# A change to a kernel

A Trainium2 kernel in raw Bass. Each change is traced through the code before it is run; then its result is given, and at the end why.

## The inputs

From the reference program:

~~~python
kernel_name = 'mk_decoder_preln_d1_seqx_r4_b7de1d'
~~~

The reference program's inputs, by name, type and shape:

~~~text
x: float32 [2, 512, 1024]
ctx_4096: float32 [2, 1024, 1024]
L0_attn_W_in: float32 [4096, 1024]
L0_attn_conv_w: float32 [2048, 4]
L0_attn_conv_b: float32 [2048]
L0_attn_Wx: float32 [96, 2048]
L0_attn_dt_ln_w: float32 [64]
L0_attn_b_ln_w: float32 [16]
L0_attn_c_ln_w: float32 [16]
L0_attn_Wdt: float32 [2048, 64]
L0_attn_dt_bias: float32 [2048]
L0_attn_A: float32 [2048, 16]
L0_attn_D_param: float32 [2048]
L0_attn_W_out: float32 [1024, 2048]
L0_xattn_x1_scale: float32 [1]
L0_xattn_x1_zp: float32 [1]
L0_xattn_x2_scale: float32 [1]
L0_xattn_x2_zp: float32 [1]
L0_ffn_w_gate: float32 [2752, 1024]
L0_ffn_w_up: float32 [2752, 1024]
L0_ffn_w_down: float32 [1024, 2752]
~~~

## The kernel

This version passes the check below. Parts that the changes do not touch are left out, as marked.

~~~python
from contextlib import ExitStack
import numpy as np
import concourse.bass as bass
from concourse import mybir
F32 = mybir.dt.float32
BF16 = mybir.dt.bfloat16
ALU = mybir.AluOpType
ACT = mybir.ActivationFunctionType
AX_X = mybir.AxisListType.X
P = 128
BATCH, L, H = 2, 512, 1024
TOK = BATCH * L
KC = H // P
TT = L // P
D, N, R, TAPS = 2048, 16, 64, 4
DC = D // P
GD = 4
GROUPS = DC // GD
NG = BATCH * GROUPS
# ... lines 20 to 29 left out
C_CONVW, C_CONVB = 0, DC * TAPS
C_D, C_DTB = C_CONVB + DC, C_CONVB + 2 * DC
C_A = C_CONVB + 3 * DC
CHAN_COLS = C_A + DC * N
def mixer(nc, keep, x, wu, wg, chan, wxT, wdtT, lnw, woutT, u_dram, bt_dram, yT_dram, attn_dram):
    ctx = ExitStack()
    with ctx:
        def sb(name, shape, dt=F32):
            return ctx.enter_context(nc.sbuf_tensor(name, shape, dt))
        def sem(name):
            return ctx.enter_context(nc.semaphore(name))
        def group_rows(lo):
# ... lines 42 to 56 stand in the diff
        chan_sb = sb("chan_sb", [P, CHAN_COLS])
        wx_buf = sb("wx_buf", [P, GD, S3])
        wdt_sb = sb("wdt_sb", [R, D])
        lnw_sb = sb("lnw_sb", [P, S3])
        ssm = sb("ssm", [S3, L])
        pn = sb("pn", [P, BATCH, TT, S3])
# ... lines 63 to 76 left out
        def col(base, c):
            return chan_sb[:, base + c:base + c + 1]
        def a_col(c, n):
            return chan_sb[:, C_A + c * N + n:C_A + c * N + n + 1]
        turn = [ctx.enter_context(nc.psum_tensor(f"turn{i}", [P, 512], F32)) for i in range(2)]
        decay_bank = [ctx.enter_context(nc.psum_tensor(f"decay{i}", [P, 512], F32)) for i in range(2)]
        ln_bank = turn + decay_bank
        bank_g = ctx.enter_context(nc.psum_tensor("bank_g", [P, 512], F32))
        bank_u = ctx.enter_context(nc.psum_tensor("bank_u", [P, 512], F32))
        bank_m = ctx.enter_context(nc.psum_tensor("bank_m", [P, 512], F32))
# ... lines 87 to 93 stand in the diff
        w_in = [sem(f"w_in{i}") for i in range(2)]
# ... lines 95 to 101 stand in the diff
        yT_loaded = sem("yT_loaded")
        attn_stored = sem("attn_stored")
# ... lines 104 to 107 left out
        ln_turned = sem("ln_turned")
        ln_evac_act = sem("ln_evac_act")
        ln_evac_dve = sem("ln_evac_dve")
        w_used = sem("w_used")
        conv_start = sem("conv_start")
        conv_tap = sem("conv_tap")
        u_done = sem("u_done")
# ... lines 115 to 122 left out
        projT_done = sem("projT_done")
        dt_mm = sem("dt_mm")
        z_step = sem("z_step")
# ... lines 126 to 179 stand in the diff
        def _(sp):
            def load_w(q):
                if q >= 2:
                    sp.wait_ge(w_used, q - 1)
                src = wu[q % DC] if q < BATCH * DC else woutT[(q - BATCH * DC) % DC]
                sp.dma_start(w_ring[:, q % 2, :], src).then_inc(w_in[q % 2], 16)
            def load_wx(Gu):
                if Gu >= 1:
# ... lines 188 to 207 stand in the diff
                sp.dma_start(wg_buf[:, :, :].rearrange("p k d -> p (k d)"), wg[G % GROUPS]).then_inc(wg_in, 16)
            def store_bt(b):
                sp.wait_ge(projT_done, b + 1)
# ... lines 211 to 217 stand in the diff
            def load_yT_last():
                sp.wait_ge(dA_done, GD * N * (NG - 1))
                sp.wait_ge(du_done, GD * (NG - 1))
                sp.dma_start(delta[:, 0, :, :], yT_dram[0, TT - 1].rearrange("p (a c) t -> p a (c t)", a=4))\
                    .then_inc(yT_loaded, 16)
            def load_yT(w):
                for i in range(2):
                    sp.wait_ge(yT_stored[i], 16 * (GD * GROUPS // 2))
                if w >= 1:
                    sp.wait_ge(w_used, BATCH * DC + DC * w)
                else:
                    sp.wait_ge(gate_mm, TT * GROUPS)
# ... lines 230 to 236 left out
            def load_wout(lo, hi, part):
                sp.dma_start(keep.wout[:, lo:hi, :], woutT[lo:hi].rearrange("c p j -> p c j")).then_inc(wout_in[part], 16)
# ... lines 239 to 248 left out
            sp.dma_start(wdt_sb[:, :], wdtT).then_inc(const_in, 16)
            sp.dma_start(lnw_sb[:, :], lnw.to_broadcast([P, S3])).then_inc(const_in, 16)
            for g in range(GROUPS):
                for j in range(GD):
                    load_w(2 + GD * g + j)
                if g == 2:
# ... lines 255 to 281 stand in the diff
                        if n == 0:
                            load_yT(g - 1)
                        for q in (2 * n, 2 * n + 1):
                            load_w(BATCH * DC + DC * (g - 1) + q)
# ... lines 286 to 295 stand in the diff
                        load_yT_last()
            sp.wait_ge(gate_mm, TT * NG)
# ... lines 298 to 302 left out
            for w in range(2):
                if w == 0:
                    for i in range(2):
                        sp.wait_ge(yT_stored[i], 16 * (GD * NG // 2))
                sp.dma_start(keep.yT[:, w, :, :], yT_dram[1, w]).then_inc(yT_loaded, 16)
            for half in range(2):
                store_attn(TT - 1, half)
            for i in range(2):
                sp.wait_ge(yT_stored[i], 16 * (GD * NG // 2))
# ... lines 312 to 314 left out
        def _(pe):
            def ln_turn(i):
                pe.wait_ge(xn_done, i + 1)
                for half in range(2):
                    f = 2 * i + half
                    if f >= 4:
                        pe.wait_ge(ln_evac_dve if f % 2 else ln_evac_act, (f - 4) // 2 + 1)
                    for k in range(4):
                        last = pe.transpose(ln_bank[f % 4][:, k * P:k * P + P],
                                            x_view[i][:, (4 * half + k) * P:(4 * half + k + 1) * P], ident[:, :])
                    last.then_inc(ln_turned, 1)
            def u_part(i, lo, hi):
# ... lines 327 to 334 stand in the diff
                    if i >= 3:
# ... lines 336 to 341 stand in the diff
                if hi == KC:
                    last.then_inc(w_used, 1)
            def take_m(user):
                if m_at[user] >= 1:
                    kind, G, *j = m_users[m_at[user] - 1]
                    if kind == "ssm":
                        pe.wait_ge(ssm_added, G + 1)
# ... lines 349 to 355 stand in the diff
                pe.wait_ge(u_done, Gu + 1)
                for j in range(GD):
                    last = pe.matmul(bank_m[0:S3, :], wx_buf[:, j, :], cbuf[:, j, :], start=(j == 0), stop=(j == GD - 1))
                last.then_inc(ssm_mm, 1)
            def turn_proj(b):
                pe.wait_ge(ssm_added, GROUPS * (b + 1))
                for t in range(TT):
                    last = pe.transpose(bank_s[:, t * S3:t * S3 + S3], ssm_sum[:, t * P:t * P + P], ident[0:S3, 0:S3])
                last.then_inc(proj_turned, 1)
            def turn_proj_back(b):
                pe.wait_ge(pn_done, b + 1)
                for t in range(TT):
# ... lines 368 to 430 stand in the diff
                    q = BATCH * DC + DC * w + c
                    pe.wait_ge(w_in[q % 2], 16 * (q // 2 + 1))
                    if c == 0:
                        pe.wait_ge(yT_loaded, 16 * (w + 1))
                        pe.wait_ge(gate_evac, TT * (GROUPS + w + 1))
                        if w >= 1:
                            pe.wait_ge(wout_evac, 2 * w)
                        else:
                            pe.wait_ge(conv_tap, 3 * BATCH * DC)
                            pe.wait_ge(projT_done, BATCH)
# ... lines 441 to 444 left out
            def wout_last(lo, hi):
                for c in range(lo, hi):
                    if c == KC:
                        pe.wait_ge(yT_loaded, 16 * TT)
                        pe.wait_ge(gate_evac, TT * NG)
# ... lines 450 to 463 left out
            for i in range(TT, TOK // P):
                ln_turn(i)
            for g in range(GROUPS):
                for j in range(GD):
                    if g >= 1:
# ... lines 469 to 484 stand in the diff
                        if b == 0 and n < GD * u_steps(G):
                            per = KC // u_steps(G)
                            k = per * (n % u_steps(G))
                            u_part(DC + GD * g + n // u_steps(G), k + per * t // TT, k + per * (t + 1) // TT)
                        if b == 1 and g >= 1 and n < 8 and t % 2 == 1:
# ... lines 490 to 502 stand in the diff
            wout_last(KC, DC)
            for j in range(GD):
                turn_y(NG - 1, j)
            wout_last(0, KC)
        @block.scalar
        def _(act):
            def ln_evac(f):
                i, half = f // 2, f % 2
                act.wait_ge(ln_turned, f + 1)
                act.activation(xT[:, 4 * half:4 * half + 4, i * P:i * P + P],
                               ln_bank[f % 4][:, :].rearrange("p (k t) -> p k t", k=4), ACT.Copy)\
                    .then_inc(ln_evac_act, 1)
            def conv_first(i):
                c = i % DC
                act.wait_ge(w_used, i + 1)
                if i == 0:
                    act.wait_ge(const_in, 48)
                if i % GD == 0 and i >= GD:
                    act.wait_ge(u_stored, 16 * (i // GD))
                    act.wait_ge(ssm_mm, i // GD)
                act.activation(cbuf[:, i % GD, :], u_bank(i)[:, :], ACT.Identity, bias=col(C_CONVB, c),
                               scale=conv_w[:, c, TAPS - 1:TAPS]).then_inc(conv_start, 1)
            def load_w_after(i):
                act.dma_start(w_ring[:, i % 2, :], wu[(i + 2) % DC]).then_inc(w_in[i % 2], 16)
# ... lines 527 to 532 stand in the diff
                    act.wait_ge(dt_mm, GD * GROUPS)
                    act.wait_ge(bt_stored, 16)
                act.activation(ssm[:, :], bank_s[0:S3, :], ACT.Copy).then_inc(projT_done, 1)
            zc = [0]
            def z_link(ins):
                zc[0] += 1
                ins.then_inc(z_step, 1)
                act.wait_ge(z_step, zc[0])
            def softplus(G, j):
                i = GD * G + j
                z = delta[:, G % 2, j, :]
                act.wait_ge(dt_mm, i + 1)
                if i >= 2:
# ... lines 546 to 592 stand in the diff
                    act.wait_ge(attn_stored, 32 * w)
                for half, bank in enumerate((bank_u, bank_s)):
                    o = (o_stage if w < WOUT_BESIDE else o_last)[half]
                    act.activation(o, bank[:, :], ACT.Copy).then_inc(wout_evac, 1)
            for i in range(TT):
                ln_evac(2 * i)
            for i in range(2):
                conv_first(i)
            for i in range(TT, TOK // P):
                ln_evac(2 * i)
            for i in range(2, DC):
# ... lines 604 to 681 stand in the diff
                               pattern=[[-1, P]], channel_multiplier=1).then_inc(ident_made, 1)
            pool.memset(mhalf[:, :], -0.5).then_inc(ident_made, 1)
            pool.wait_ge(ident_made, 3)
            for b in range(BATCH):
# ... lines 686 to 691 left out
                pool.tensor_tensor(r, r, mhalf[:, :], ALU.pow).then_inc(rs_done, 1)
# ... lines 693 to 712 stand in the diff
                dve.wait_ge(x_in[i], 16)
# ... lines 714 to 718 left out
                dve.tensor_scalar(rstd[:, i:i + 1], mv[:, i, 1:2], LN_EPS, None, ALU.add).then_inc(stat, 1)
# ... lines 720 to 723 left out
            def ln_evac(f):
                i, half = f // 2, f % 2
                dve.wait_ge(ln_turned, f + 1)
                dve.tensor_copy(xT[:, 4 * half:4 * half + 4, i * P:i * P + P],
                                ln_bank[f % 4][:, :].rearrange("p (k t) -> p k t", k=4)).then_inc(ln_evac_dve, 1)
            def conv_rest(i):
                c = i % DC
                dve.wait_ge(conv_start, i + 1)
                for tap in range(1, TAPS):
                    if tap >= 2:
                        dve.wait_ge(conv_tap, 3 * i + tap - 1)
                    o = cbuf[:, i % GD, tap:L]
                    dve.scalar_tensor_tensor(o, u_bank(i)[:, 0:L - tap], conv_w[:, c, TAPS - 1 - tap:TAPS - tap], o,
                                             ALU.mult, ALU.add).then_inc(conv_tap, 1)
            def add_ssm(Gu):
                b = Gu // GROUPS
                dve.wait_ge(ssm_mm, Gu + 1)
                if Gu % GROUPS == 0:
                    ins = dve.tensor_copy(ssm_sum[:, :], bank_m[0:S3, :])
                else:
                    dve.wait_ge(ssm_added, Gu)
                    ins = dve.tensor_tensor(ssm_sum[:, :], bank_m[0:S3, :], ssm_sum[:, :], ALU.add)
                ins.then_inc(ssm_added, 1)
# ... lines 747 to 752 left out
            def mean_squares(b):
                dve.wait_ge(proj_turned, b + 1)
                v = pn[:, b, :, :]
                link(dve.tensor_copy(v, bank_s[:, 0:TT * S3].rearrange("p (t a) -> p t a", a=S3)))
                link(dve.tensor_tensor(sq, v, v, ALU.mult))
                for k, (lo, hi) in enumerate(parts):
                    link(dve.tensor_reduce(rs[:, :, k:k + 1], sq[:, :, lo:hi], AX_X, ALU.add))
                link(dve.tensor_scalar(rs[:, :, 0:1], rs[:, :, 0:1], 1.0 / R, RMS_EPS, ALU.mult, ALU.add))
                dve.tensor_scalar(rs[:, :, 1:3], rs[:, :, 1:3], 1.0 / N, RMS_EPS, ALU.mult, ALU.add)\
                    .then_inc(ms_done, 1)
            def normalise(b):
                v = pn[:, b, :, :]
                dve.wait_ge(rs_done, b + 1)
                for k, (lo, hi) in enumerate(parts):
                    ins = dve.tensor_tensor(v[:, :, lo:hi], v[:, :, lo:hi],
                                            rs[:, :, k:k + 1].to_broadcast([P, TT, hi - lo]), ALU.mult)
                    link(ins)
                dve.tensor_tensor(v, v, lnw_sb[:, :].unsqueeze(1).to_broadcast([P, TT, S3]), ALU.mult)\
                    .then_inc(pn_done, 1)
            def delta_add(G, j):
# ... lines 773 to 779 stand in the diff
                dve.wait_ge(dbu_done, q + 1)
                h = hbuf[:, s % 4, j, :]
# ... lines 782 to 796 stand in the diff
                ln_apply(i)
            for i in range(TT, TOK // P):
# ... lines 799 to 818 left out
            for G in range(NG):
                b, g = G // GROUPS, G % GROUPS
                for n in range(N):
                    s = N * G + n
                    for j in range(GD):
# ... lines 824 to 841 stand in the diff
    BESIDE = [[((TT, TT + 1), DC // 4 * i, DC // 4 * (i + 1))] for i in range(4)]
# ... lines 843 to 850 left out
    with ctx:
        def sb(name, shape, dt=F32):
            return ctx.enter_context(nc.sbuf_tensor(name, shape, dt))
        def sem(name):
            return ctx.enter_context(nc.semaphore(name))
# ... lines 856 to 985 left out
        def _(pe):
# ... lines 987 to 999 left out
            def last_shared(use, done_b, done_d):
                at = shared.index(use)
# ... lines 1002 to 1060 left out
        def _(act):
# ... lines 1062 to 1067 left out
            def correction(b):
                act.wait_ge(colsum, b + 1)
                for half in range(2):
                    act.activation(corr[:, b, half * 512:half * 512 + 512], bank_p[half][:, :], ACT.Identity,
                                   bias=c_(KRR), scale=c_(NR1)).then_inc(corr_done, 1)
# ... lines 1073 to 1133 left out
        def _(dve):
# ... lines 1135 to 1153 left out
            def stage_a(i):
                dve.wait_ge(x_load[i % XR], 16 * (i // XR + 1))
                tile = i
                if tile < FIRST:
                    dve.wait_ge(attn_load, 16 * (tile + 1))
                    ins = dve.tensor_tensor(xr[:, i % XR, :], xr[:, i % XR, :], attn[:, :], ALU.add)
                else:
                    dve.wait_ge(out_mm, tile - FIRST + 1)
                    for half in range(2):
                        o = xr[:, i % XR, half * 512:half * 512 + 512]
                        ins = dve.tensor_tensor(o, bank_o[(tile - FIRST) % 2][half][:, :], o, ALU.add)
# ... lines 1165 to 1251 left out
def feed_forward(nc, keep, w_gate, w_up, w_down, x2_dram, out):
# ... lines 1253 to 1257 left out
    with ctx:
        def sb(name, shape, dt=F32):
            return ctx.enter_context(nc.sbuf_tensor(name, shape, dt))
        def sem(name):
            return ctx.enter_context(nc.semaphore(name))
# ... lines 1263 to 1288 left out
        bank = [ctx.enter_context(nc.psum_tensor(f"bank{i}", [P, 512], F32)) for i in range(8)]
# ... lines 1290 to 1304 left out
        gate_mm = sem("gate2_mm")
# ... lines 1306 to 1393 left out
        def _(pe):
            def turn(key):
# ... lines 1396 to 1548 left out
        def _(dve):
# ... lines 1550 to 1569 left out
            def scale_products(c, b):
                r = rows(c)
                sx = keep.sx[0:r, b * L:b * L + L]
# ... lines 1573 to 1662 left out
        self.sx = sx
        self.am, self.sw, self.iw = (rows[:, i, :, :] for i in range(3))
        self.ident = ident
def program(nc, x, wu, wg, chan, wxT, wdtT, lnw, woutT, context, scales, w_gate, w_up, w_down, out):
    def scratch(name, shape):
        return nc.dram_tensor(name, shape, F32, kind="Internal").ap()
    u_dram = scratch("u_scratch", (NG, P, GD * L))
    bt_dram = scratch("bt_scratch", (BATCH, N, L))
# ... lines 1671 to 1673 left out
    with nc.sbuf_tensor("wout", [P, DC, H], F32) as wout, nc.sbuf_tensor("codes", [P, KC * TOK // 2], F32) as codes, \
            nc.sbuf_tensor("sx", [P, TOK], F32) as sx, nc.sbuf_tensor("ident", [P, P], F32) as ident, \
            nc.sbuf_tensor("row_scales", [P, 3, 2, OC], F32) as rows:
        keep = Keep(wout, codes, sx, ident, rows)
# ... lines 1678 to 1712 left out
~~~

## The check

Each version is built for the chip and then run in the instruction-level simulator with its race detector on. The run must end, and the outputs must be finite and agree with the reference within bounds. A version can fail by a data race, a semaphore race, a deadlock, NaN or inf, wrong values, a read of memory that it has not written, or a refusal by the build. The simulator fills memory that was never written with NaN and refuses most reads of bytes that still belong to an earlier tile.

## Change 1, to the kernel above

~~~diff
--- before.py
+++ after.py
@@ -42,15 +42,16 @@
             return keep.wout[:, lo:lo + 2, :].rearrange("p a (c t) -> p (a c) t", t=L)
         xT = keep.wout[:, 0:KC, :]
         cbuf = group_rows(KC)
-        ubuf = group_rows(KC + 2)
+        ubuf = [group_rows(KC + 2), sb("ubuf1", [P, GD, L])]
         w_ring = keep.wout[:, KC + 4:KC + 6, :]
         du = [group_rows(KC + 6), sb("du", [P, GD, L])]
         delta = sb("delta", [P, 2, GD, L])
         soft = sb("soft", [P, 2, L])
-        b_row = keep.sx[:, :].rearrange("p (i t) -> p i t", i=2)
+        b_more = sb("b_more", [P, 2, L])
+        b_row = [keep.sx[:, 0:L], keep.sx[:, L:2 * L], b_more[:, 0, :], b_more[:, 1, :]]
         hbuf = sb("hbuf", [P, 4, GD, L])
         acc = sb("acc", [P, 2, TT, GD * P])
-        gbuf = sb("gbuf", [P, TT, GD * P])
+        gbuf = sb("gbuf", [P, GD, L])
         wg_buf = keep.codes_space[:, :].rearrange("p (k d) -> p k d", k=KC)
         y_out = sb("y_out", [P, 2, L])
         ident = keep.ident
@@ -87,7 +88,12 @@
         bank_s = ctx.enter_context(nc.psum_tensor("bank_s", [P, 512], F32))
         def u_bank(i):
             return (bank_u, bank_s, bank_g)[i % 3] if i < DC else (bank_u, bank_s)[i % 2]
-        gate_bank = (bank_g, bank_u)
+        def gate_bank(G, j):
+            return bank_g if j % 2 == 0 else bank_u if G in (0, GROUPS - 1) else bank_s
+        def dt_bank(G, j):
+            if G == 0:
+                return (bank_m, turn[0], turn[1], bank_s)[j]
+            return bank_s if G == GROUPS and j % 2 else bank_m
         x_in = [sem(f"x_in{i}") for i in range(TOK // P)]
         const_in = sem("const_in")
         wout_in = [sem(f"wout_in{i}") for i in range(3)]
@@ -95,7 +101,7 @@
         wg_in = sem("wg_in")
         wx_in = sem("wx_in")
         u_in = sem("u_in")
-        b_in = [sem(f"b_in{i}") for i in range(2)]
+        b_in = [sem(f"b_in{i}") for i in range(4)]
         u_stored = sem("u_stored")
         bt_stored = sem("bt_stored")
         yT_stored = [sem(f"yT_stored{i}") for i in range(2)]
@@ -126,54 +132,53 @@
         soft_done = sem("soft_done")
         delta_done = sem("delta_done")
         du_done = sem("du_done")
-        ud_done = sem("ud_done")
         dA_done = sem("dA_done")
         dbu_done = sem("dbu_done")
         scan_done = sem("scan_done")
         turned = sem("turned")
-        acc_init = sem("acc_init")
         mac_done = sem("mac_done")
         gate_mm = sem("gate_mm")
         gate_evac = sem("gate_evac")
         gate_silu = sem("gate_silu")
         y_done = sem("y_done")
         y_turned = sem("y_turned")
-        y_evac = sem("y_evac")
+        y_sum = sem("y_sum")
         wout_evac = sem("wout_evac")
         block = ctx.enter_context(nc.Block())
         STEPS = NG * N
-        DT_AT = (8, 9, 10, 11)
-        G3_DT = (9, 10, 11, 12)
-        MS_AT, RMS_AT, NORM_AT = 7, 8, 8
+        MS_AT, RMS_AT, NORM_AT = 8, 8, 9
         EARLY_GATE = 2
         WOUT_BESIDE = GROUPS - 1
         def u_steps(G):
             return 1 if G == GROUPS - 1 else 2
+        def u_chunk_ready(G, n):
+            done = n - 1 - u_steps(G)
+            if G < GROUPS and done >= 0 and done % u_steps(G) == 0 and done // u_steps(G) < GD:
+                return done // u_steps(G)
+            return None
         def gate_range(G, n):
             first = EARLY_GATE * KC if G == 0 else 0
             lo, per = (9, 3) if G == 0 else (5, 3) if G == GROUPS - 1 else (8, 4)
             return tuple(min(max(first + per * (n + d - lo), first), TT * KC) for d in (0, 1))
         def delta_chunks(G, n):
-            at = G3_DT if G == GROUPS - 1 else DT_AT
+            at = (9, 9, 10, 10) if G == GROUPS - 1 else (6, 7, 8, 9)
             return [j for j in range(GD) if at[j] == n and G + 1 < NG]
         def gate_copies(G, n):
-            at = (-1, -1, 12, 15) if G == 0 else (8, 11, 13, 15) if G == GROUPS - 1 else (10, 12, 14, 15)
-            return [t for t in range(TT) if at[t] == n]
+            at = (-1, -1, 13, 15) if G == 0 else (9, 12, 14, 16) if G == GROUPS - 1 else (11, 13, 15, 16)
+            return [j for j in range(GD) if at[j] == n]
         def bank_turn(G, m, tt):
-            return (N + 1) * TT * G + TT * m + tt + 1
+            return N * TT * G + TT * m + tt + 1
         def mac(s, tt):
             return TT * s + tt + 1
         m_users = []
         for c in range(GROUPS):
             m_users.append(("ssm", c))
-        m_users += [("dt", 0, j) for j in range(GD)]
+        m_users += [("dt", 0, 0)]
         for G in range(NG):
             y_users = [("y", G - 1, j) for j in range(GD)] if G >= 1 else []
-            dt_users = [("dt", G + 1, j) for j in range(GD)] if G + 1 < NG else []
-            if G == GROUPS - 1:
-                m_users += y_users[:2] + [("ssm", GROUPS + G)] + y_users[2:] + dt_users
-            else:
-                m_users += y_users + dt_users + ([("ssm", GROUPS + G)] if G < GROUPS else [])
+            dt_users = [("dt", G + 1, j) for j in range(GD) if dt_bank(G + 1, j) is bank_m] if G + 1 < NG else []
+            ssm_users = [("ssm", GROUPS + G)] if G < GROUPS else []
+            m_users += y_users + (ssm_users + dt_users if G == GROUPS - 1 else dt_users + ssm_users)
         m_users += [("y", NG - 1, j) for j in range(GD)]
         m_at = {u: i for i, u in enumerate(m_users)}
         @block.sync
@@ -188,20 +193,17 @@
                     sp.wait_ge(ssm_mm, Gu)
                 sp.dma_start(wx_buf[:, :, :], wxT[:, GD * (Gu % GROUPS):GD * (Gu % GROUPS) + GD, :])\
                     .then_inc(wx_in, 16)
-            def store_u(Gu):
-                sp.wait_ge(u_done, Gu + 1)
-                sp.dma_start(u_dram[Gu], cbuf[:, :, :].rearrange("p j t -> p (j t)")).then_inc(u_stored, 16)
             def load_u(G):
                 sp.wait_ge(u_stored, 16 * (G + 1))
-                if G >= 1:
-                    sp.wait_ge(turned, bank_turn(G - 1, 0, TT - 1))
-                sp.dma_start(ubuf[:, :, :].rearrange("p j t -> p (j t)"), u_dram[G]).then_inc(u_in, 16)
+                if G >= 2:
+                    sp.wait_ge(y_sum, GD * (G - 1))
+                sp.dma_start(ubuf[G % 2][:, :, :].rearrange("p j t -> p (j t)"), u_dram[G]).then_inc(u_in, 16)
             def load_b(s):
-                if s >= 2:
-                    sp.wait_ge(dbu_done, GD * (s - 1))
+                if s >= 4:
+                    sp.wait_ge(dbu_done, GD * (s - 3))
                 sp.wait_ge(bt_stored, 16 * (s // (N * GROUPS) + 1))
-                sp.dma_start(b_row[:, s % 2, :], bt_dram[s // (N * GROUPS), s % N:s % N + 1, :]
-                             .rearrange("a t -> a t").to_broadcast([P, L])).then_inc(b_in[s % 2], 16)
+                sp.dma_start(b_row[s % 4], bt_dram[s // (N * GROUPS), s % N:s % N + 1, :]
+                             .rearrange("a t -> a t").to_broadcast([P, L])).then_inc(b_in[s % 4], 16)
             def load_wg(G):
                 if G >= 1:
                     sp.wait_ge(gate_mm, TT * G)
@@ -211,7 +213,7 @@
                 sp.dma_start(bt_dram[b], ssm[R:R + N, :]).then_inc(bt_stored, 16)
             def store_y(G, j):
                 i = GD * G + j
-                sp.wait_ge(y_evac, i + 1)
+                sp.wait_ge(y_done, i + 1)
                 dst = yT_dram[G // GROUPS, :, :, GD * (G % GROUPS) + j, :].rearrange("t p c -> p t c")
                 sp.dma_start(dst, y_out[:, i % 2, :].rearrange("p (t c) -> p t c", t=TT))\
                     .then_inc(yT_stored[i % 2], 16)
@@ -255,27 +257,23 @@
                     load_wg(0)
                 if g >= 1:
                     load_wx(g)
-                store_u(g)
             load_u(0)
             load_wx(GROUPS)
             store_bt(0)
-            load_b(0)
-            load_b(1)
-            wq = BATCH * DC + 0
+            for s in range(4):
+                load_b(s)
             for G in range(NG):
                 b, g = G // GROUPS, G % GROUPS
                 for n in range(N):
                     s = N * G + n
-                    if s + 1 < STEPS and s >= 1:
-                        load_b(s + 1)
+                    if s + 4 < STEPS:
+                        load_b(s + 4)
                     if n == 1 and G >= 1:
                         load_wg(G)
-                    if n == 2 and G + 1 < NG:
+                    if n == (2 if G == 0 else 7) and G + 1 < NG:
                         load_u(G + 1)
                     if b == 0 and n == 1 and g >= 1:
                         load_wx(GROUPS + g)
-                    if b == 0 and n == (7 if g == GROUPS - 1 else 11):
-                        store_u(GROUPS + g)
                     if G == GROUPS - 1 and n == 10:
                         store_bt(1)
                     if b == 1 and g >= 1 and n < 8:
@@ -286,10 +284,10 @@
                     if b == 1 and g >= 1 and n == 9:
                         for half in range(2):
                             store_attn(g - 1, half)
-                    if G >= 1 and 6 <= n < 6 + GD:
-                        store_y(G - 1, n - 6)
+                    if G >= 1 and 3 <= n < 3 + GD:
+                        store_y(G - 1, n - 3)
                     if G == NG - 1 and n == 10:
-                        sp.wait_ge(turned, bank_turn(NG - 1, 0, TT - 1))
+                        sp.wait_ge(y_sum, GD * (NG - 1))
                         sp.wait_ge(w_used, BATCH * DC + DC * WOUT_BESIDE)
                         sp.wait_ge(dbu_done, GD * N * (NG - 1))
                         load_wout(KC, DC, 0)
@@ -327,8 +325,10 @@
                 b = i // DC
                 if lo == 0:
                     pe.wait_ge(w_in[i % 2], 16 * (i // 2 + 1))
-                    if i >= DC and i % GD == 0:
-                        pe.wait_ge(gate_evac, TT * ((i - DC) // GD) or EARLY_GATE)
+                    if i == DC:
+                        pe.wait_ge(gate_evac, EARLY_GATE)
+                    elif i > DC and (i - DC) % GD == (0 if i - DC == GD else 1) and i > DC + 1:
+                        pe.wait_ge(gate_evac, TT * ((i - DC) // GD))
                     if i % DC == 0:
                         pe.wait_ge(ln_evac_act, TT * (b + 1))
                         pe.wait_ge(ln_evac_dve, TT * (b + 1))
@@ -336,6 +336,7 @@
                         pe.wait_ge(conv_tap, 3 * (i - 2 if i < DC else min(i - 1, DC) if i < DC + 2 else i - 1))
                     if i == DC + 1:
                         pe.wait_ge(projT_done, 1)
+                        pe.wait_ge(delta_done, GD)
                 for k in range(lo, hi):
                     last = pe.matmul(u_bank(i)[:, :], w_ring[:, i % 2, k * P:k * P + P], xT[:, k, b * L:b * L + L],
                                      start=(k == 0), stop=(k == KC - 1))
@@ -349,7 +350,7 @@
                     elif kind == "dt":
                         pe.wait_ge(delta_done, GD * G + j[0] + 1)
                     else:
-                        pe.wait_ge(y_evac, GD * G + j[0] + 1)
+                        pe.wait_ge(y_sum, GD * G + j[0] + 1)
             def ssm_product(Gu):
                 take_m(("ssm", Gu))
                 pe.wait_ge(wx_in, 16 * (Gu + 1))
@@ -368,63 +369,60 @@
                     last = pe.transpose(bank_s[0:S3, t * P:t * P + P], pn[:, b, t, :], ident[:, :])
                 last.then_inc(proj_back, 1)
             def dt_product(G, j):
-                take_m(("dt", G, j))
+                if dt_bank(G, j) is bank_m:
+                    take_m(("dt", G, j))
+                elif G == GROUPS and j == 3:
+                    pe.wait_ge(delta_done, GD * G + 2)
                 if j == 0:
                     pe.wait_ge(const_in, 48)
+                if j <= 1:
                     pe.wait_ge(projT_done, G // GROUPS + 1)
                 c = GD * (G % GROUPS) + j
-                pe.matmul(bank_m[:, :], wdt_sb[:, c * P:c * P + P], ssm[0:R, :], start=True, stop=True)\
+                pe.matmul(dt_bank(G, j)[:, :], wdt_sb[:, c * P:c * P + P], ssm[0:R, :], start=True, stop=True)\
                     .then_inc(dt_mm, 1)
             def gate_part(G, lo, hi):
                 b = G // GROUPS
                 for q in range(lo, hi):
-                    t, k = q // KC, q % KC
+                    j, k = q // KC, q % KC
                     if q == 0:
                         pe.wait_ge(wg_in, 16 * (G + 1))
-                        if G == 0:
-                            pe.wait_ge(conv_tap, 3 * DC)
-                    if k == 0 and TT * G + t >= 2:
-                        pe.wait_ge(gate_evac, TT * G + t - 1)
-                    if k == 0 and t == 1:
+                    if k == 0 and GD * G + j >= 2:
+                        pe.wait_ge(gate_evac, GD * G + j - 1)
+                    if k == 0 and j == 0 and G == 0:
+                        pe.wait_ge(conv_tap, 3 * (DC - 1))
+                    if k == 0 and j == 1:
                         if b == 0:
                             pe.wait_ge(conv_tap, 3 * (DC + (GD * (G + 1) if G else 0)))
                         elif G > GROUPS:
                             pe.wait_ge(wout_evac, 2 * (G - GROUPS))
-                    mm = pe.matmul(gate_bank[t % 2][:, :], xT[:, k, b * L + t * P:b * L + t * P + P], wg_buf[:, k, :],
+                        else:
+                            pe.wait_ge(projT_done, BATCH)
+                            pe.wait_ge(delta_done, GD * (GROUPS + 1))
+                    if k == 0 and j == 3 and G == 0:
+                        pe.wait_ge(conv_tap, 3 * (DC + GD))
+                    mm = pe.matmul(gate_bank(G, j)[:, :], wg_buf[:, k, j * P:j * P + P], xT[:, k, b * L:b * L + L],
                                    start=(k == 0), stop=(k == KC - 1))
                     if k == KC - 1:
                         mm.then_inc(gate_mm, 1)
-            def turn_ud(G):
-                pe.wait_ge(ud_done, G + 1)
-                for t in range(TT):
-                    if t >= 2:
-                        pe.wait_ge(acc_init, TT * G + t - 1)
-                    elif G >= 1:
-                        pe.wait_ge(mac_done, mac(N * G - 1, t + 2))
-                    elif t == 0:
-                        pe.wait_ge(ln_evac_act, TOK // P)
-                        pe.wait_ge(ln_evac_dve, TOK // P)
-                    for j in range(GD):
-                        last = pe.transpose(turn[t % 2][:, j * P:j * P + P], ubuf[:, j, t * P:t * P + P], ident[:, :])
-                    last.then_inc(turned, 1)
             def turn_state(G, n, t):
                 s = N * G + n
                 if t == 0:
                     pe.wait_ge(scan_done, GD * (s + 1))
                 if t >= 2:
                     pe.wait_ge(mac_done, mac(s, t - 2))
-                elif n >= 1:
+                elif s >= 1:
                     pe.wait_ge(mac_done, mac(s - 1, t + 2))
                 else:
-                    pe.wait_ge(acc_init, TT * G + t + 3)
+                    pe.wait_ge(delta_done, GD)
                 for j in range(GD):
                     last = pe.transpose(turn[t % 2][:, j * P:j * P + P], hbuf[:, s % 4, j, t * P:t * P + P], ident[:, :])
                 last.then_inc(turned, 1)
             def turn_y(G, j):
                 take_m(("y", G, j))
-                pe.wait_ge(y_done, G + 1)
+                if j == 0:
+                    pe.wait_ge(mac_done, mac(N * G + N - 1, TT - 1))
                 for t in range(TT):
-                    last = pe.transpose(bank_m[:, t * P:t * P + P], gbuf[:, t, j * P:j * P + P], ident[:, :])
+                    last = pe.transpose(bank_m[:, t * P:t * P + P], acc[:, G % 2, t, j * P:j * P + P], ident[:, :])
                 last.then_inc(y_turned, 1)
             def wout_part(w, lo, hi):
                 for c in range(lo, hi):
@@ -469,16 +467,16 @@
                         u_part(GD * g + j, 0, KC)
                     if g >= 1 and j == 1:
                         ssm_product(g - 1)
+            gate_part(0, 0, KC)
             ssm_product(GROUPS - 1)
-            gate_part(0, 0, KC)
+            gate_part(0, KC, KC + 1)
             turn_proj(0)
-            gate_part(0, KC, 2 * KC)
+            gate_part(0, KC + 1, 2 * KC)
             turn_proj_back(0)
             for j in range(GD):
                 dt_product(0, j)
             for G in range(NG):
                 b, g = G // GROUPS, G % GROUPS
-                turn_ud(G)
                 for n in range(N):
                     for t in range(TT):
                         turn_state(G, n, t)
@@ -490,13 +488,13 @@
                             wout_part(g - 1, 2 * n + t // 2, 2 * n + t // 2 + 1)
                         lo, hi = gate_range(G, n)
                         gate_part(G, lo + (hi - lo) * t // TT, lo + (hi - lo) * (t + 1) // TT)
-                    if G >= 1 and 4 <= n < 4 + GD:
-                        turn_y(G - 1, n - 4)
-                    if G < GROUPS - 1 and n == 13 or G == GROUPS - 1 and n == 5:
+                    if G >= 1 and n < GD:
+                        turn_y(G - 1, n)
+                    if G < GROUPS - 1 and n == 10 or G == GROUPS - 1 and n == 5:
                         ssm_product(GROUPS + g)
                     if G == GROUPS - 1 and n == 6:
                         turn_proj(1)
-                    if G == GROUPS - 1 and n == NORM_AT:
+                    if G == GROUPS - 1 and n == 8:
                         turn_proj_back(1)
                     for j in delta_chunks(G, n):
                         dt_product(G + 1, j)
@@ -527,6 +525,9 @@
             def u_silu(Gu):
                 act.wait_ge(conv_tap, 3 * GD * (Gu + 1))
                 act.activation(cbuf[:, :, :], cbuf[:, :, :], ACT.Silu).then_inc(u_done, 1)
+            def store_u(Gu):
+                act.wait_ge(u_done, Gu + 1)
+                act.dma_start(u_dram[Gu], cbuf[:, :, :].rearrange("p j t -> p (j t)")).then_inc(u_stored, 16)
             def copy_proj(b):
                 act.wait_ge(proj_back, b + 1)
                 if b == 1:
@@ -546,47 +547,31 @@
                     act.wait_ge(delta_done, i - 1)
                 dt_bias = col(C_DTB, GD * (G % GROUPS) + j)
                 t = soft[:, i % 2, :]
-                act.activation(z, bank_m[:, :], ACT.Relu, bias=dt_bias)
-                z_link(act.activation(t, bank_m[:, :], ACT.Abs, bias=dt_bias))
+                bank = dt_bank(G, j)
+                act.activation(z, bank[:, :], ACT.Relu, bias=dt_bias)
+                z_link(act.activation(t, bank[:, :], ACT.Abs, bias=dt_bias))
                 z_link(act.activation(t, t, ACT.Exp, scale=-1.0))
-                act.activation(bank_m[:, :], t, ACT.Ln, bias=1.0).then_inc(soft_done, 1)
-            def times_d(G):
-                act.wait_ge(du_done, GD * (G + 1))
-                for j in range(GD):
-                    last = act.activation(ubuf[:, j, :], ubuf[:, j, :], ACT.Copy, scale=col(C_D, GD * (G % GROUPS) + j))
-                last.then_inc(ud_done, 1)
+                act.activation(bank[:, :], t, ACT.Ln, bias=1.0).then_inc(soft_done, 1)
             def decay(s, j):
                 G, n = s // N, s % N
                 q = GD * s + j
                 if q >= 2:
                     act.wait_ge(scan_done, q - 1)
-                if n == 0 and j == 0:
-                    act.wait_ge(delta_done, GD * (G + 1))
+                if n == 0:
+                    act.wait_ge(delta_done, GD * G + j + 1)
                 if q == 0:
                     act.wait_ge(ln_evac_dve, TOK // P)
                 act.activation(decay_bank[q % 2][:, :], delta[:, G % 2, j, :], ACT.Exp,
                                scale=a_col(GD * (G % GROUPS) + j, n)).then_inc(dA_done, 1)
-            def init_acc(G):
-                if G >= 2:
-                    act.wait_ge(y_done, G - 1)
-                for t in range(TT):
-                    act.wait_ge(turned, bank_turn(G, 0, t))
-                    act.activation(acc[:, G % 2, t, :], turn[t % 2][:, :], ACT.Copy).then_inc(acc_init, 1)
-            def gate_copy(G, t):
-                act.wait_ge(gate_mm, TT * G + t + 1)
-                if t == 0 and G >= 1:
-                    act.wait_ge(y_turned, GD * G)
-                act.activation(gbuf[:, t, :], gate_bank[t % 2][:, :], ACT.Copy).then_inc(gate_evac, 1)
+            def gate_copy(G, j):
+                act.wait_ge(gate_mm, GD * G + j + 1)
+                if G >= 1:
+                    act.wait_ge(y_done, GD * (G - 1) + j + 1)
+                act.activation(gbuf[:, j, :], gate_bank(G, j)[:, :], ACT.Copy).then_inc(gate_evac, 1)
             def silu_gate(G):
                 act.wait_ge(gate_evac, TT * (G + 1))
                 act.activation(gbuf[:, :, :], gbuf[:, :, :], ACT.Silu).then_inc(gate_silu, 1)
                 act.preload_act_table_set(LOG_EXP)
-            def copy_y(G, j):
-                i = GD * G + j
-                act.wait_ge(y_turned, i + 1)
-                if i >= 2:
-                    act.wait_ge(yT_stored[i % 2], 16 * (i // 2))
-                act.activation(y_out[:, i % 2, :], bank_m[:, :], ACT.Copy).then_inc(y_evac, 1)
             def wout_copy(w):
                 act.wait_ge(w_used, BATCH * DC + (DC * (w + 1) if w < WOUT_BESIDE else DC * w + 1))
                 if w >= 1:
@@ -604,78 +589,83 @@
                 conv_first(i)
                 if i % GD == GD - 1:
                     u_silu(i // GD)
+                    store_u(i // GD)
             act.preload_act_table_set(LOG_EXP)
             gate_copy(0, 0)
             copy_proj(0)
             gate_copy(0, 1)
-            for j in range(GD):
-                softplus(0, j)
+            softplus(0, 0)
+            softplus(0, 1)
             for j in range(2):
                 decay(0, j)
-            times_d(0)
+            softplus(0, 2)
+            softplus(0, 3)
             for G in range(NG):
                 b, g = G // GROUPS, G % GROUPS
                 for n in range(N):
                     s = N * G + n
                     for j in range(2, GD):
                         decay(s, j)
+                    if n == 0 and G >= 1:
+                        for j in gate_copies(G - 1, N):
+                            gate_copy(G - 1, j)
+                    if b == 1 and g >= 1 and n == 9:
+                        wout_copy(g - 1)
+                    if G == GROUPS - 1 and n == 10:
+                        copy_proj(1)
+                    for i, j in enumerate(delta_chunks(G, n - 2)):
+                        if i == 0:
+                            softplus(G + 1, j)
                     if s + 1 < STEPS:
                         for j in range(2):
                             decay(s + 1, j)
-                    if n == 0:
-                        init_acc(G)
                     if n == 0 and G >= 1:
                         silu_gate(G - 1)
-                    if b == 0 and n < GD * u_steps(G) and (n + 1) % u_steps(G) == 0:
-                        i = DC + GD * g + n // u_steps(G)
-                        conv_first(i)
-                        if i + 2 < BATCH * DC:
-                            load_w_after(i)
-                    if b == 1 and g >= 1 and n == 8:
-                        wout_copy(g - 1)
-                    if G >= 1 and 5 <= n < 5 + GD:
-                        copy_y(G - 1, n - 5)
-                    if b == 0 and n == (5 if G == GROUPS - 1 else 10):
+                    for i, j in enumerate(delta_chunks(G, n - 2)):
+                        if i == 1:
+                            softplus(G + 1, j)
+                    c = u_chunk_ready(G, n)
+                    if c is not None:
+                        conv_first(DC + GD * g + c)
+                        if GD * g + c + 2 < DC:
+                            load_w_after(DC + GD * g + c)
+                    if b == 0 and n == (5 if G == GROUPS - 1 else 9):
                         u_silu(GROUPS + g)
+                        store_u(GROUPS + g)
                         act.preload_act_table_set(LOG_EXP)
-                    if G == GROUPS - 1 and n == NORM_AT:
-                        copy_proj(1)
-                    for j in delta_chunks(G, n - 1):
-                        softplus(G + 1, j)
-                    for t in gate_copies(G, n):
-                        gate_copy(G, t)
-                    if n == 15 and G + 1 < NG:
-                        times_d(G + 1)
+                    for j in gate_copies(G, n):
+                        gate_copy(G, j)
+            for j in gate_copies(NG - 1, N):
+                gate_copy(NG - 1, j)
             silu_gate(NG - 1)
-            for j in range(GD):
-                copy_y(NG - 1, j)
             wout_copy(TT - 1)
         @block.gpsimd
         def _(pool):
-            def times_b(s):
+            def times_b(s, j):
                 G, n = s // N, s % N
-                pool.wait_ge(b_in[s % 2], 16 * (s // 2 + 1))
-                if s >= 4:
-                    pool.wait_ge(turned, bank_turn((s - 4) // N, (s - 4) % N + 1, TT - 1))
+                if j == 0:
+                    pool.wait_ge(b_in[s % 4], 16 * (s // 4 + 1))
+                    if s >= 4:
+                        pool.wait_ge(turned, bank_turn((s - 4) // N, (s - 4) % N, TT - 1))
+                    if s == 0:
+                        pool.wait_ge(ln_turned, 2 * (TOK // P))
                 if n == 0:
-                    pool.wait_ge(du_done, GD * (G + 1))
-                if s == 0:
-                    pool.wait_ge(ln_turned, 2 * (TOK // P))
-                for j in range(GD):
-                    pool.tensor_tensor(hbuf[:, s % 4, j, :], du[G % 2][:, j, :], b_row[:, s % 2, :], ALU.mult)\
-                        .then_inc(dbu_done, 1)
+                    pool.wait_ge(du_done, GD * G + j + 1)
+                pool.tensor_tensor(hbuf[:, s % 4, j, :], du[G % 2][:, j, :], b_row[s % 4], ALU.mult).then_inc(dbu_done, 1)
             def times_u(G, j):
                 i = GD * G + j
                 pool.wait_ge(delta_done, i + 1)
                 pool.wait_ge(u_in, 16 * (G + 1))
                 if G >= 2 and j == 0:
                     pool.wait_ge(dbu_done, GD * N * (G - 1))
-                pool.tensor_tensor(du[G % 2][:, j, :], delta[:, G % 2, j, :], ubuf[:, j, :], ALU.mult)\
+                pool.tensor_tensor(du[G % 2][:, j, :], delta[:, G % 2, j, :], ubuf[G % 2][:, j, :], ALU.mult)\
                     .then_inc(du_done, 1)
-            def gated(G):
-                pool.wait_ge(mac_done, mac(N * G + N - 1, TT - 1))
+            def gated(G, j):
+                i = GD * G + j
+                pool.wait_ge(y_sum, i + 1)
                 pool.wait_ge(gate_silu, G + 1)
-                pool.tensor_tensor(gbuf[:, :, :], acc[:, G % 2, :, :], gbuf[:, :, :], ALU.mult).then_inc(y_done, 1)
+                y = y_out[:, i % 2, :]
+                pool.tensor_tensor(y, y, gbuf[:, j, :], ALU.mult).then_inc(y_done, 1)
             pool.memset(ident[:, :], 0.0).then_inc(ident_made, 1)
             pool.wait_ge(ident_made, 1)
             pool.affine_select(out=ident[:, :], in_=ident[:, :], compare_op=ALU.not_equal, fill=1.0, base=0,
@@ -693,20 +683,22 @@
             rms(0)
             for j in range(GD):
                 times_u(0, j)
-            times_b(0)
+                times_b(0, j)
             for G in range(NG):
                 b, g = G // GROUPS, G % GROUPS
                 for n in range(N):
                     s = N * G + n
                     if s + 1 < STEPS:
-                        times_b(s + 1)
+                        for j in range(GD):
+                            times_b(s + 1, j)
                     if G == GROUPS - 1 and n == RMS_AT:
                         rms(1)
-                    if n == 1 and G >= 1:
-                        gated(G - 1)
-                    for j in delta_chunks(G, n - 2):
+                    if G >= 1 and 2 <= n < 2 + GD:
+                        gated(G - 1, n - 2)
+                    for j in delta_chunks(G, n - 3):
                         times_u(G + 1, j)
-            gated(NG - 1)
+            for j in range(GD):
+                gated(NG - 1, j)
         @block.vector
         def _(dve):
             def ln_stats(i):
@@ -773,7 +765,15 @@
                 i = GD * G + j
                 dve.wait_ge(soft_done, i + 1)
                 z = delta[:, G % 2, j, :]
-                dve.tensor_tensor(z, bank_m[:, :], z, ALU.add).then_inc(delta_done, 1)
+                dve.tensor_tensor(z, dt_bank(G, j)[:, :], z, ALU.add).then_inc(delta_done, 1)
+            def sum_y(G, j):
+                i = GD * G + j
+                dve.wait_ge(y_turned, i + 1)
+                dve.wait_ge(u_in, 16 * (G + 1))
+                if i >= 2:
+                    dve.wait_ge(yT_stored[i % 2], 16 * (i // 2))
+                dve.scalar_tensor_tensor(y_out[:, i % 2, :], ubuf[G % 2][:, j, :], col(C_D, GD * (G % GROUPS) + j),
+                                         bank_m[:, :], ALU.mult, ALU.add).then_inc(y_sum, 1)
             def scan(s, j):
                 q = GD * s + j
                 dve.wait_ge(dA_done, q + 1)
@@ -782,15 +782,16 @@
                 dve.tensor_tensor_scan(h, decay_bank[q % 2][:, :], h, 0.0, ALU.mult, ALU.add).then_inc(scan_done, 1)
             def add_states(s, t):
                 G, n = s // N, s % N
-                dve.wait_ge(turned, bank_turn(G, n + 1, t))
+                dve.wait_ge(turned, bank_turn(G, n, t))
+                a = acc[:, G % 2, t, :]
+                c = R + N + n
+                state = turn[t % 2][:, :]
                 if n == 0:
-                    dve.wait_ge(acc_init, TT * G + t + 1)
+                    dve.tensor_scalar(a, state, pn[:, G // GROUPS, t, c:c + 1], None, ALU.mult).then_inc(mac_done, 1)
                 else:
                     dve.wait_ge(mac_done, mac(s - 1, t))
-                a = acc[:, G % 2, t, :]
-                c = R + N + n
-                dve.scalar_tensor_tensor(a, turn[t % 2][:, :], pn[:, G // GROUPS, t, c:c + 1], a,
-                                         ALU.mult, ALU.add).then_inc(mac_done, 1)
+                    dve.scalar_tensor_tensor(a, state, pn[:, G // GROUPS, t, c:c + 1], a, ALU.mult, ALU.add)\
+                        .then_inc(mac_done, 1)
             for i in range(TT):
                 ln_stats(i)
             for i in range(TT):
@@ -824,18 +825,24 @@
                         scan(s, j)
                         if s >= 1:
                             add_states(s - 1, j)
-                    if b == 0 and 1 <= n <= GD * u_steps(G) and n % u_steps(G) == 0:
-                        conv_rest(DC + GD * g + n // u_steps(G) - 1)
-                    if G < GROUPS - 1 and n == 14 or G == GROUPS - 1 and n == 6:
-                        add_ssm(GROUPS + g)
-                    if G == GROUPS - 1 and n == MS_AT:
-                        mean_squares(1)
-                    if G == GROUPS - 1 and n == NORM_AT:
-                        normalise(1)
-                    for j in delta_chunks(G, n - 2):
-                        delta_add(G + 1, j)
+                        if j == 1:
+                            if G >= 1 and 2 <= n < 2 + GD:
+                                sum_y(G - 1, n - 2)
+                            c = u_chunk_ready(G, n - 1)
+                            if c is not None:
+                                conv_rest(DC + GD * g + c)
+                            if G < GROUPS - 1 and n == 12 or G == GROUPS - 1 and n == 7:
+                                add_ssm(GROUPS + g)
+                            if G == GROUPS - 1 and n == MS_AT:
+                                mean_squares(1)
+                            if G == GROUPS - 1 and n == NORM_AT:
+                                normalise(1)
+                            for c in delta_chunks(G, n - 3):
+                                delta_add(G + 1, c)
             for t in range(TT):
                 add_states(STEPS - 1, t)
+            for j in range(GD):
+                sum_y(NG - 1, j)
 def attend(nc, keep, x, yT_dram, attn_dram, ctx_in, scales, w_gate, w_up, x2_dram):
     FIRST = TT
     NT = TOK // P
~~~

### Trace

1. Hunks in order.
- Buffers: `ubuf` becomes two buffers (`ubuf1` is new), `b_row` has four slots (`b_more` is new), and `gbuf` becomes channel-major.
- Banks: `gate_bank(G, j)` and `dt_bank(G, j)` are new. `dt_bank` uses `turn[0]`, `turn[1]` and `bank_s` for G = 0, and `bank_s` for odd j at G = 4.
- Semaphores: `b_in` grows to 4, `ud_done` and `acc_init` go, and `y_evac` becomes `y_sum`.
- Schedule: `delta_chunks` uses (6, 7, 8, 9), or (9, 9, 10, 10) at G = 3. `u_chunk_ready`, `gate_copies`, `bank_turn` and `m_users` also change.
- Sync: `store_u` moves to scalar, and the waits of `load_u`, `load_b` and `store_y` change.
- PE: `u_part` waits, `take_m` on `y_sum`, `dt_product`, swapped gate operands, `turn_ud` gone, `turn_y` reads `acc`.
- Scalar: `times_d`, `init_acc` and `copy_y` go, and softplus and conv move.
- Pool: `times_b(s, j)`, `gated(G, j)` on `y_out`, `times_u` at `n - 3`.
- Vector: `sum_y` is new, the first `add_states` uses `tensor_scalar`, and side work moves inside `if j == 1`.

2. Space. `ubuf1` adds 4·512·4 = 8192 bytes and `b_more` adds 4096 bytes. Lines 63 to 76 are left out and may hold more buffers, so the total cannot be formed. PSUM still has eight 2 KiB tensors. The semaphore count is unchanged: two removed, two added.

3. Prologue banks. `gate_part(0, 0, KC)` writes `bank_g`. Its last conv user is i = 14 (14 % 3 = 2), and `conv_tap >= 45` covers it. For j = 1 on `bank_u`, the last user is i = 15, covered by 48. `dt_product(0, 3)` on `bank_s` follows the wait `projT_done, G // GROUPS + 1`, which comes after the copy out of that bank. The next user, `u_part(17)`, has the added `pe.wait_ge(delta_done, GD)`. `turn_state` at s = 0 has the same wait before it writes `turn[0]` or `turn[1]`. These banks hold. The exact place of the vector `ln_evac` calls among the left-out lines 799 to 818 is unseen.

4. Prologue order. Scalar runs `softplus(0, 0)`, `softplus(0, 1)`, two decays, then `softplus(0, 2)`, which waits `delta_done >= 1`. `decay(0, 0)` needs `delta_done >= 1` and `decay(0, 1)` needs 2. The vector adds need only the earlier `soft_done` values. No cycle appears there.

5. Turn counts. `bank_turn(G, m, tt) = 64G + 4m + tt + 1`. PE increments `turned` once per (s, t), so after n = 7 of G = 0 it stands at 32. State n = 8, t = 0 asks for 33. The formula agrees with the removal of `turn_ud`. `times_b(4)` asks for state 0, t = 3, i.e. 4, which is right for a four-slot `hbuf`.

6. `b_row`. Slot s % 4 is reloaded by `load_b(s)` after `dbu_done >= 4(s - 3)`. For s = 4 this is 4, meaning all four products of s = 0 are done. The pool waits `b_in[0] >= 32` for s = 4. Each slot has its own semaphore, and the next load is ordered behind use of the last, so the counts are unambiguous.

7. `dt_product` for G + 1 = 1. Where does PE issue each chunk, and when does vector release the bank? At G = 0, `at = (6, 7, 8, 9)`, so PE issues (1, 0) at the end of n = 6 and (1, 1) at the end of n = 7. Both use `bank_m`, because `dt_bank(1, j)` returns `bank_m`. In `m_users` they are adjacent, so `take_m(("dt", 1, 1))` executes `pe.wait_ge(delta_done, GD * G + j[0] + 1)` for (1, 0), which is `delta_done >= 5`.

8. Who raises `delta_done` to 5? Only `delta_add(1, 0)`. Scalar runs `softplus(1, 0)` at `delta_chunks(G, n - 2)`, n = 8. Vector calls it under `for c in delta_chunks(G, n - 3)`, so n = 9, and inside `if j == 1`. By then the loop at s = 9 must have issued `scan(9, 0)`, `add_states(8, 0)`, `scan(9, 1)` and `add_states(8, 1)`. `add_states(8, 0)` begins with `dve.wait_ge(turned, bank_turn(0, 8, 0))`, which is 33.

9. Can PE reach 33? Its stream is in order: `turn_state(0, 7, 0..3)` brings `turned` to 32, then `dt_product(1, 1)` waits for `delta_done >= 5`. `turn_state(0, 8, 0)` comes behind that wait. Vector waits at 33 before it can issue `delta_add(1, 0)`. This closes a cycle: PE waits for vector, and vector waits for PE. No other engine increments either semaphore. The old placement was chunk 1 on PE at n = 9 and `delta_add` of chunk 0 on vector at n = 10, which needed only states up to n = 9, already turned. The lag of three against a PE spacing of one is what breaks.

10. Do the streams reach that point? At n = 6 PE's `take_m(("dt", 1, 0))` looks back to `("dt", 0, 0)`, `delta_done >= 1`, met. For G = 0 conv, chunk c runs on scalar at n = 2c + 3 and vector at n = 2c + 4. `u_part(18)` at n = 4 needs `conv_tap >= 51`, from vector n = 4, which needs only state 3. `u_part(19)` at n = 6 needs 54, from vector n = 6 and state 5. Both proceed, so the stop is at the end of n = 7.

11. Group 3, briefly. `u_part(30)` at n = 2, t = 0 needs conv 28, which vector runs at n = 3 after `add_states(50, 1)`. That needs the t = 1 turn of n = 2, behind the PE wait. This is a second cycle of the same kind. Also `dt_product(4, 2)` at n = 10 wants `delta_done >= 17`, from vector n = 12, behind states of n = 11: a third.

12. Other new accesses. `sum_y` reads `ubuf[G % 2]` after `u_in`, and `load_u(G)` for G ≥ 2 waits `y_sum >= 4(G - 1)`, so reuse is ordered. `sum_y` reads one PSUM tensor and one SBUF tensor plus a pointer scalar, within the Trainium skill's PSUM page limit of one PSUM tensor input for VectorE. `gated` touches SBUF only, as GpSimd requires. The swapped gate matmul has a 128-column stationary operand and a 512-column moving operand, filling one bank.

13. Weighing. The cycle at G = 0, n = 7 depends on no timing: both waits are in fixed in-order streams and have a single source each. Later cycles are never reached. No race was found in the bank changes before it, and space stays a small unknown. The expected first failure is a deadlock, with PE at `delta_done >= 5` and vector at `turned >= 33`.

Verdict before the run: it deadlocks (chance of passing: 3 in 100).

### Result

The version deadlocked.

~~~text
DeadlockException: Deadlock detected!
simulate(): machine quiescent with 6 timeline(s) still parked — deadlock:
  Core 0: DVE waits for PE, PE waits for DVE.
  The program has branches, so an instruction said to be still to come may never run.
  Core 0: DVE is stuck at I-7722 (EventSemaphore, just before kernel.py:793): turned (Sem155) is 32 and must be >= 33. PE I-1275 (Matmult, kernel.py:418) would add 1, but comes 6 instructions after I-1268, where PE is stuck; 479 more instructions would add to it.
  Core 0: PE is stuck at I-1268 (EventSemaphore, just before kernel.py:381): delta_done (Sem150) is 4 and must be >= 5. DVE I-7731 (TensorTensor, kernel.py:768) would add 1, but comes 6 instructions after I-7722, where DVE is stuck; 27 more instructions would add to it.
  Core 0: ACT is stuck at I-4878 (Activation, kernel.py:564): scan_done (Sem154) is 37 and must be >= 38. DVE I-7726 (TensorScalarPtr, kernel.py:782) would add 1, but comes 3 instructions after I-7722, where DVE is stuck; 474 more instructions would add to it.
  Core 0: SP is stuck at I-155 (EventSemaphore, just before kernel.py:205): dbu_done (Sem153) is 44 and must be >= 48. PL I-6360 (TensorTensor, kernel.py:654) would add 1, but comes 3 instructions after I-6356, where PL is stuck; 467 more instructions would add to it.
  Core 0: PL is stuck at I-6356 (EventSemaphore, just before kernel.py:661): delta_done (Sem150) is 4 and must be >= 5. DVE I-7731 (TensorTensor, kernel.py:768) would add 1, but comes 6 instructions after I-7722, where DVE is stuck; 27 more instructions would add to it.
~~~

## Trying a fix

Steps 8 and 9 found it: DVE before line 793 needs `turned` 33 and has 32; PE before line 381 needs `delta_done` 5 and has 4. ACT, SP and PL only follow. Step 11's cycles need the same cure: softplus, `delta_add` and the convolution one state earlier.

~~~diff
--- before.py
+++ after.py
@@ -153,5 +153,5 @@
             return 1 if G == GROUPS - 1 else 2
         def u_chunk_ready(G, n):
-            done = n - 1 - u_steps(G)
+            done = n - u_steps(G)
             if G < GROUPS and done >= 0 and done % u_steps(G) == 0 and done // u_steps(G) < GD:
                 return done // u_steps(G)
@@ -614,5 +614,5 @@
                     if G == GROUPS - 1 and n == 10:
                         copy_proj(1)
-                    for i, j in enumerate(delta_chunks(G, n - 2)):
+                    for i, j in enumerate(delta_chunks(G, n - 1)):
                         if i == 0:
                             softplus(G + 1, j)
@@ -622,5 +622,5 @@
                     if n == 0 and G >= 1:
                         silu_gate(G - 1)
-                    for i, j in enumerate(delta_chunks(G, n - 2)):
+                    for i, j in enumerate(delta_chunks(G, n - 1)):
                         if i == 1:
                             softplus(G + 1, j)
@@ -838,5 +838,5 @@
                             if G == GROUPS - 1 and n == NORM_AT:
                                 normalise(1)
-                            for c in delta_chunks(G, n - 3):
+                            for c in delta_chunks(G, n - 2):
                                 delta_add(G + 1, c)
             for t in range(TT):
~~~

PE at the end of state n then waits only for vector work of n + 1, which needs turns 0 and 1 of n. That holds for chunks 6 to 9, the state product at 10 and group 3's pairs. `u_part(30)` at n = 2 finds convolution 28 done at n = 2. No count or buffer changes. Left are races or deadlocks past state 8 that the first stop hid, unseen buffer aliases and the unseen space total. Chance of passing: 77 in 100.

The patched version passed the check.

The run confirms that the four hunks together remove the deadlock, as the check passed; the patched version was not run on a chip, and no hunk was tested alone. It cures the fault and gives up one trip of slack before softplus and the convolution. Wider spacing in `delta_chunks` could also mend the cycles between the delta chunks, but it alone leaves the convolution cycle of group 3 and the wait of `ssm_product` on the fourth `delta_add`. The forecast's "waits only for vector work" is too narrow: `dt_product(4, 0)` also waits on scalar's `projT_done`.

## Why change 1 failed

PE and vector are in-order streams. A PE wait at the end of trip n can rest on vector side work no later than trip n + 1, and a wait at t = 0 on none later than trip n. Before the change, `delta_add` ran two trips after its product and group 3's convolution one trip after its chunk, which kept both limits. The rule comes from the code and the message. A chip would hang too: the Trainium skill's page "Debugging Trainium Hangs" lists unsatisfiable semaphore waits as a usual cause.

The trace in hindsight. The forecast was right, and steps 7 to 9 decided it. Step 11's two later cycles recount correctly: `u_part(30)` needs `conv_tap >= 87`, and `dt_product(4, 2)` needs `delta_done >= 17`. Neither was reached in the failing run, and the patched version has neither. The trace left out more of the kind. `u_part(31)` at n = 3 and `dt_product(4, 3)` at n = 10 repeat step 11's two cycles. A different one is that `ssm_product` at n = 10 in groups 0 to 2 waits on the fourth `delta_add`, which the failing version runs at n = 12 and the patched version at n = 11. Step 2's space doubt is settled too, because the version built and ran.

To carry over. When a software-pipelined schedule changes which loop trip issues a product and which trip frees its bank, check each bank reuse: the freeing call must need only turns that PE issues before it waits for that release.
